# Pairwise bilinear interactions of embedded fields feeding a three-layer MLP

A Trainium2 kernel in raw Bass, and a series of changes to it. Each change is traced through the code, then its result is given.

The batch is cut into eight tiles of 128 rows; the Pool queue gathers 32 embedding rows per sample into one of two `emb` buffers. PE transposes the fields in groups of four, ACT and DVE split each transpose into a rounded part and a remainder in `split_t`, and SP copies these by DMA into one of four `twice_t` slots. The 496 pairs are worked in 42 blocks: PE multiplies into one of three `u_ps` slots, DVE multiplies by the other field into one of four `prod` slots, and ACT and DVE share the sums into `h0`. During the next tile, or after the last one, PE and ACT run the MLP on `h0` in four steps. Counting semaphores such as `u_ready`, `multiplied`, `summed_a`, `hi_done`, `lo_done` and `doubled` order every hand-over.

## The inputs

The reference program's inputs, by name, type and shape:

~~~text
dense_ctx: float32 [1024, 16]
ids: int32 [1024, 32]
tbl_0: float32 [12500, 64]
tbl_1: float32 [125000, 64]
tbl_2: float32 [1000, 64]
tbl_3: float32 [12500, 64]
tbl_4: float32 [12500, 64]
tbl_5: float32 [125000, 64]
tbl_6: float32 [12500, 64]
tbl_7: float32 [125000, 64]
tbl_8: float32 [1000, 64]
tbl_9: float32 [1000, 64]
tbl_10: float32 [1000, 64]
tbl_11: float32 [1000, 64]
tbl_12: float32 [1250, 64]
tbl_13: float32 [1000, 64]
tbl_14: float32 [1250, 64]
tbl_15: float32 [12500, 64]
tbl_16: float32 [1250, 64]
tbl_17: float32 [1000, 64]
tbl_18: float32 [12500, 64]
tbl_19: float32 [1250, 64]
tbl_20: float32 [12500, 64]
tbl_21: float32 [12500, 64]
tbl_22: float32 [1250, 64]
tbl_23: float32 [1000, 64]
tbl_24: float32 [1250, 64]
tbl_25: float32 [1250, 64]
tbl_26: float32 [1000, 64]
tbl_27: float32 [1000, 64]
tbl_28: float32 [1000, 64]
tbl_29: float32 [1000, 64]
tbl_30: float32 [1000, 64]
tbl_31: float32 [1000, 64]
W_top1: float32 [512, 512]
b_top1: float32 [512]
W_top2: float32 [512, 256]
b_top2: float32 [256]
W_top3: float32 [256, 1]
L0_rec_kernel: float32 [64, 496, 64]
~~~

## The kernel

This version passes the check below.

~~~python
from contextlib import ExitStack
import numpy as np
import concourse.bass as bass
from concourse import mybir
F32 = mybir.dt.float32
F32R = mybir.dt.float32r
I32 = mybir.dt.int32
ALU = mybir.AluOpType
ACT = mybir.ActivationFunctionType
AX_X = mybir.AxisListType.X
P = 128
FIELDS = 32
EMBED = 64
BATCH = 1024
DENSE = 16
HID1, HID2 = 512, 256
TILES = BATCH // P
PAIRS = FIELDS * (FIELDS - 1) // 2
BANK = 8
FULL = 2 * BANK
GROUP = 4
GROUPS = FIELDS // GROUP
AHEAD = 3
DSLOTS = AHEAD + 1
CHUNK = BANK
CHUNKS = PAIRS // CHUNK
KSLOTS = 4
USLOTS = 3
K_AHEAD = 3
def pair(j, i):
    return j * (j - 1) // 2 + i
def plan_blocks():
    groups = []
    for g in range(GROUPS):
        blocks = []
        for j in range(GROUP * g, GROUP * g + GROUP):
            if j == 0:
                continue
            if j > FULL:
                n = BANK if j - BANK <= FULL else FULL
                blocks += [[(j, 0, n)], [(j, n, j - n)]]
            elif blocks and sum(n for _, _, n in blocks[-1]) + j <= FULL:
                blocks[-1].append((j, 0, j))
            else:
                blocks.append([(j, 0, j)])
        groups.append(blocks)
    return groups
GROUP_BLOCKS = plan_blocks()
BLOCKS = [b for g in GROUP_BLOCKS for b in g]
NB = len(BLOCKS)
FIRST = [sum(len(b) for b in GROUP_BLOCKS[:g]) for g in range(GROUPS + 1)]
WIDTH = [sum(n for _, _, n in b) for b in BLOCKS]
START = [sum(WIDTH[:k]) for k in range(NB + 1)]
PSLOTS = 4
ACT_SHARE = 0.40
ON_ACT = [round(w * ACT_SHARE) for w in WIDTH]
assert NB % USLOTS == 0 and 2 * NB % PSLOTS == 0
def product_slot(u, k):
    return (u * NB + k) % PSLOTS
MLP_AT = {3: 0, 4: 1, 5: 2, 6: 3}
def chunks_for(k):
    return -(-START[min(k, NB - 1) + 1] // CHUNK)
def turn_block(g):
    return min(FIRST[g] + USLOTS, FIRST[g + 1]) - 1
def build(nc, ids, tables, k_pairs, dense, w1, b1, w2, b2, w3, ident, out):
    with ExitStack() as ctx:
        def sb(name, shape, dt=F32):
            return ctx.enter_context(nc.sbuf_tensor(name, shape, dt))
        def sem(name):
            return ctx.enter_context(nc.semaphore(name))
        k_split = sb("k_split", [P, PAIRS * EMBED], F32R)
        k_raw = sb("k_raw", [EMBED, KSLOTS, CHUNK * EMBED])
        emb = [sb(f"emb{u}", [P, FIELDS * EMBED]) for u in range(2)]
        split_t = sb("split_t", [P, 2, GROUP // 2, 2, P], F32R)
        twice_t = sb("twice_t", [P, DSLOTS, GROUP // 2, 2, 2, P], F32R)
        prod = sb("prod", [P, PSLOTS, FULL * EMBED])
        h0 = [sb(f"h0_{u}", [P, 512]) for u in range(2)]
        h0_t = sb("h0_t", [P, 4, P])
        h1_t = sb("h1_t", [P, 4, P])
        h2_t = sb("h2_t", [P, 2, P])
        y_row = sb("y_row", [1, P])
        w1_sb = sb("w1_sb", [P, 4, HID1])
        w2_sb = sb("w2_sb", [P, 4, HID2])
        w3_sb = sb("w3_sb", [P, 2])
        b1_sb = sb("b1_sb", [P, 4])
        b2_sb = sb("b2_sb", [P, 2])
        id_sb = sb("id_sb", [P, P])
        ids_all = sb("ids_all", [P, TILES, FIELDS], I32)
        ids_now = [sb(f"ids_now{u}", [P, FIELDS], I32) for u in range(2)]
        u_ps = [ctx.enter_context(nc.psum_tensor(f"u_ps{s}", [P, FULL * EMBED], F32)) for s in range(USLOTS)]
        t_ps = ctx.enter_context(nc.psum_tensor("t_ps", [P, 512], F32))[:, 0:GROUP // 2 * P].rearrange(
            "p (m b) -> p m b", b=P)
        mlp_ps = ctx.enter_context(nc.psum_tensor("mlp_ps", [P, 4, P], F32))
        ids_loaded = sem("ids_loaded")
        ids_copied = sem("ids_copied")
        id_loaded = sem("id_loaded")
        weights_loaded = sem("weights_loaded")
        dense_loaded = [sem(f"dense_loaded{u}") for u in range(2)]
        gathered = [[sem(f"gathered{u}_{g}") for g in range(GROUPS)] for u in range(2)]
        k_loaded = [sem(f"k_loaded{s}") for s in range(KSLOTS)]
        k_hi_done = sem("k_hi_done")
        k_lo_done = sem("k_lo_done")
        transposed = sem("transposed")
        hi_done = sem("hi_done")
        lo_done = sem("lo_done")
        doubled = [sem(f"doubled{s}") for s in range(DSLOTS)]
        u_ready = sem("u_ready")
        multiplied = sem("multiplied")
        summed_v = sem("summed_v")
        summed_a = sem("summed_a")
        mlp_mm = sem("mlp_mm")
        mlp_out = sem("mlp_out")
        stored = sem("stored")
        block = ctx.enter_context(nc.Block())
        @block.gpsimd
        def _(pool):
            pool.wait_ge(ids_loaded, 16)
            copies_register = pool.alloc_register("copies")
            def tile(t, u):
                copies = t + 1
                if not isinstance(t, int):
                    pool.reg_mov(copies_register, t + 1)
                    copies = pool.snap(copies_register)
                nc.gpsimd.tensor_copy(ids_now[u][:], ids_all[:, t, :]).then_inc(ids_copied, 1)
                pool.wait_ge(ids_loaded, 16)
                pool.wait_ge(ids_copied, copies)
                for f in range(FIELDS):
                    nc.gpsimd.indirect_dma_start(
                        emb[u][:, f * EMBED:(f + 1) * EMBED], None, tables[f],
                        bass.IndirectOffsetOnAxis(ap=ids_now[u][:, f:f + 1], axis=0),
                    ).then_inc(gathered[u][f // GROUP], 16)
            tile(0, 0)
            tile(1, 1)
            with pool.Fori(1, TILES // 2) as it:
                for u in range(2):
                    t = 2 * it + u
                    pool.wait_ge(multiplied, (t - 1) * NB)
                    tile(t, u)
        @block.sync
        def _(sp):
            sp.dma_start(ids_all[:], ids.rearrange("(t p) f -> p t f", p=P)).then_inc(ids_loaded, 16)
            sp.dma_start(id_sb[:], ident).then_inc(id_loaded, 16)
            def double(t, g):
                sp.wait_ge(lo_done, t * GROUPS + g + 1)
                for parity in range(2):
                    for half in range(2):
                        sp.dma_start(
                            twice_t[half * EMBED:(half + 1) * EMBED, g % DSLOTS, :, parity].bitcast(F32),
                            split_t[parity * EMBED:(parity + 1) * EMBED, g % 2].bitcast(F32),
                        ).then_inc(doubled[g % DSLOTS], 16)
            def load_dense(t, u):
                sp.dma_start(h0[u][:, PAIRS:], dense[bass.ts(t, P), :]).then_inc(dense_loaded[u], 16)
            def tile(t, u, last=False):
                for g in range(GROUPS):
                    if g + AHEAD < GROUPS:
                        double(t, g + AHEAD)
                    elif not last:
                        double(t + 1, g + AHEAD - GROUPS)
                    if g == 1:
                        load_dense(t, u)
            for g in range(AHEAD):
                double(0, g)
            sp.dma_start(w1_sb[:], w1.rearrange("(c p) n -> p c n", p=P)).then_inc(weights_loaded, 16)
            sp.dma_start(w2_sb[:], w2.rearrange("(c p) n -> p c n", p=P)).then_inc(weights_loaded, 16)
            sp.dma_start(w3_sb[:], w3).then_inc(weights_loaded, 16)
            sp.dma_start(b1_sb[:], b1).then_inc(weights_loaded, 16)
            sp.dma_start(b2_sb[:], b2).then_inc(weights_loaded, 16)
            tile(0, 0)
            with sp.Fori(1, TILES - 1, 2) as t1:
                for d in range(2):
                    tile(t1 + d, (1 + d) % 2)
            tile(TILES - 1, (TILES - 1) % 2, last=True)
            sp.wait_ge(stored, 16 * TILES)
        @block.scalar
        def _(act):
            act.sem_inc(mlp_out, 1)
            def load_k(c):
                act.dma_start(
                    k_raw[:, c % KSLOTS], k_pairs[:, c * CHUNK * EMBED:(c + 1) * CHUNK * EMBED],
                ).then_inc(k_loaded[c % KSLOTS], 16)
            k_next = [0]
            def round_k(upto):
                while k_next[0] < min(upto, CHUNKS):
                    c = k_next[0]
                    act.wait_ge(k_loaded[c % KSLOTS], 16 * (c // KSLOTS + 1))
                    nc.scalar.activation(
                        k_split[0:EMBED, c * CHUNK * EMBED:(c + 1) * CHUNK * EMBED], k_raw[:, c % KSLOTS], ACT.Copy,
                    ).then_inc(k_hi_done, 1)
                    if c >= 2 and c - 2 + KSLOTS < CHUNKS:
                        act.wait_ge(k_lo_done, c - 1)
                        load_k(c - 2 + KSLOTS)
                    k_next[0] += 1
            def round_group(t, g, reused=True):
                act.wait_ge(transposed, t * GROUPS + g + 1)
                if reused:
                    before = g - 2 if g >= 2 else g - 2 + GROUPS
                    turn = (t if g >= 2 else t - 1) * (GROUPS // DSLOTS) + before // DSLOTS
                    act.wait_ge(doubled[before % DSLOTS], 64 * (turn + 1))
                nc.scalar.activation(split_t[:, g % 2, :, 0], t_ps, ACT.Copy).then_inc(hi_done, 1)
            def sum_block(t, u, k):
                act.wait_ge(multiplied, t * NB + k + 1)
                for n in range(ON_ACT[k]):
                    product = prod[:, product_slot(u, k), n * EMBED:(n + 1) * EMBED]
                    last = nc.scalar.activation(product, product, ACT.Copy,
                                                accum_out=h0[u][:, START[k] + n:START[k] + n + 1])
                last.then_inc(summed_a, 1)
            def mlp_step(t, step):
                act.wait_ge(mlp_mm, 4 * t + step + 1)
                if step == 0:
                    last = nc.scalar.activation(h0_t[:], mlp_ps[:], ACT.Copy)
                elif step == 1:
                    for m in range(4):
                        last = nc.scalar.activation(h1_t[:, m], mlp_ps[:, m], ACT.Relu, bias=b1_sb[:, m:m + 1])
                elif step == 2:
                    for m in range(2):
                        last = nc.scalar.activation(h2_t[:, m], mlp_ps[:, m], ACT.Relu, bias=b2_sb[:, m:m + 1])
                else:
                    act.wait_ge(stored, 16 * t)
                    last = nc.scalar.activation(y_row[:], mlp_ps[0:1, 0], ACT.Copy)
                last.then_inc(mlp_out, 1)
                if step == 3:
                    act.wait_ge(mlp_out, 4 * t + 5)
                    act.dma_start(out[:, bass.ts(t, P)], y_row[:]).then_inc(stored, 16)
            def tile(t, u, first=False, last=False):
                for g in range(GROUPS):
                    if first:
                        round_k(chunks_for(FIRST[g] + K_AHEAD))
                    if not first and g in MLP_AT:
                        mlp_step(t - 1, MLP_AT[g])
                    for k in range(FIRST[g], FIRST[g + 1]):
                        if first:
                            round_k(chunks_for(k + K_AHEAD + 1))
                        if k == min(turn_block(g) + 1, FIRST[g + 1] - 1):
                            if g + AHEAD < GROUPS:
                                round_group(t, g + AHEAD)
                            elif not last:
                                round_group(t + 1, g + AHEAD - GROUPS)
                        sum_block(t, u, k)
            for c in range(KSLOTS):
                load_k(c)
            round_k(chunks_for(0))
            for g in range(AHEAD):
                round_group(0, g, reused=g >= 2)
            act.wait_ge(weights_loaded, 80)
            tile(0, 0, first=True)
            with act.Fori(1, TILES - 1, 2) as t1:
                for d in range(2):
                    tile(t1 + d, (1 + d) % 2)
            tile(TILES - 1, (TILES - 1) % 2, last=True)
            for step in range(4):
                mlp_step(TILES - 1, step)
        @block.vector
        def _(dve):
            k_next = [0]
            def split_k(upto):
                while k_next[0] < min(upto, CHUNKS):
                    c = k_next[0]
                    cols = slice(c * CHUNK * EMBED, (c + 1) * CHUNK * EMBED)
                    dve.wait_ge(k_hi_done, c + 1)
                    nc.vector.tensor_tensor(k_split[EMBED:P, cols], k_raw[:, c % KSLOTS],
                                            k_split[0:EMBED, cols].bitcast(F32), ALU.subtract).then_inc(k_lo_done, 1)
                    k_next[0] += 1
            def split_group(t, g):
                dve.wait_ge(hi_done, t * GROUPS + g + 1)
                nc.vector.tensor_tensor(split_t[:, g % 2, :, 1], t_ps,
                                        split_t[:, g % 2, :, 0].bitcast(F32), ALU.subtract).then_inc(lo_done, 1)
            def multiply(t, u, k):
                dve.wait_ge(u_ready, t * NB + k + 1)
                if k >= PSLOTS or not isinstance(t, int) or t > 0:
                    dve.wait_ge(summed_a, t * NB + k + 1 - PSLOTS)
                    dve.wait_ge(summed_v, t * NB + k + 1 - PSLOTS)
                product = prod[:, product_slot(u, k)]
                at = 0
                for j, i, n in BLOCKS[k]:
                    cols = slice(at * EMBED, (at + n) * EMBED)
                    last = nc.vector.tensor_tensor(product[:, cols], u_ps[k % USLOTS][:, cols],
                                                   emb[u][:, i * EMBED:(i + n) * EMBED], ALU.mult)
                    at += n
                last.then_inc(multiplied, 1)
            def sum_block(t, u, k):
                dve.wait_ge(multiplied, t * NB + k + 1)
                product = prod[:, product_slot(u, k), ON_ACT[k] * EMBED:WIDTH[k] * EMBED]
                nc.vector.tensor_reduce(h0[u][:, START[k] + ON_ACT[k]:START[k + 1]],
                                        product.rearrange("p (n e) -> p n e", e=EMBED), AX_X, ALU.add,
                                        ).then_inc(summed_v, 1)
            def tile(t, u, first=False, last=False):
                for g in range(GROUPS):
                    for k in range(FIRST[g], FIRST[g + 1]):
                        if first:
                            split_k(chunks_for(k + K_AHEAD))
                        if k == FIRST[g + 1] - 1:
                            if g + AHEAD < GROUPS:
                                split_group(t, g + AHEAD)
                            elif not last:
                                split_group(t + 1, g + AHEAD - GROUPS)
                        multiply(t, u, k)
                        if k > 0:
                            sum_block(t, u, k - 1)
                sum_block(t, u, NB - 1)
            split_k(chunks_for(0))
            for g in range(AHEAD):
                split_group(0, g)
            tile(0, 0, first=True)
            with dve.Fori(1, TILES - 1, 2) as t1:
                for d in range(2):
                    tile(t1 + d, (1 + d) % 2)
            tile(TILES - 1, (TILES - 1) % 2, last=True)
        @block.tensor
        def _(pe):
            def transpose_group(t, g, u):
                turn = (t // 2 if isinstance(t, int) else (t - u) // 2) + 1
                pe.wait_ge(gathered[u][g], 16 * GROUP * turn)
                if g > 0 or not isinstance(t, int) or t > 0:
                    pe.wait_ge(lo_done, t * GROUPS + g)
                for m in range(GROUP // 2):
                    f = GROUP * g + 2 * m
                    last = nc.tensor.transpose(t_ps[:, m], emb[u][:, f * EMBED:(f + 2) * EMBED], id_sb[:])
                last.then_inc(transposed, 1)
            def block_u(t, k):
                if k >= USLOTS or not isinstance(t, int) or t > 0:
                    pe.wait_ge(multiplied, t * NB + k + 1 - USLOTS)
                at = 0
                for j, i, n in BLOCKS[k]:
                    slot = j // GROUP % DSLOTS
                    done = 0
                    while done < n:
                        m = min(n - done, BANK - (at + done) % BANK)
                        dst = u_ps[k % USLOTS][:, (at + done) * EMBED:(at + done + m) * EMBED]
                        src = k_split[:, (pair(j, i) + done) * EMBED:(pair(j, i) + done + m) * EMBED]
                        for part in range(2):
                            last = nc.tensor.matmul(dst, twice_t[:, slot, j % GROUP // 2, j % 2, part], src,
                                                    start=(part == 0), stop=(part == 1))
                        done += m
                    at += n
                last.then_inc(u_ready, 1)
            def mlp_step(t, u, step):
                pe.wait_ge(mlp_out, 4 * t + step + 1)
                if step == 0:
                    pe.wait_ge(summed_v, (t + 1) * NB)
                    pe.wait_ge(summed_a, (t + 1) * NB)
                    turn = (t // 2 if isinstance(t, int) else (t - u) // 2) + 1
                    pe.wait_ge(dense_loaded[u], 16 * turn)
                    for c in range(4):
                        last = nc.tensor.transpose(mlp_ps[:, c], h0[u][:, c * P:(c + 1) * P], id_sb[:])
                elif step == 1:
                    for m in range(4):
                        for c in range(4):
                            last = nc.tensor.matmul(mlp_ps[:, m], w1_sb[:, c, m * P:(m + 1) * P], h0_t[:, c],
                                                    start=(c == 0), stop=(c == 3))
                elif step == 2:
                    for m in range(2):
                        for c in range(4):
                            last = nc.tensor.matmul(mlp_ps[:, m], w2_sb[:, c, m * P:(m + 1) * P], h1_t[:, c],
                                                    start=(c == 0), stop=(c == 3))
                else:
                    for c in range(2):
                        last = nc.tensor.matmul(mlp_ps[0:1, 0], w3_sb[:, c:c + 1], h2_t[:, c],
                                                start=(c == 0), stop=(c == 1))
                last.then_inc(mlp_mm, 1)
            def tile(t, u, first=False, last=False):
                for g in range(GROUPS):
                    if not first and g in MLP_AT:
                        mlp_step(t - 1, 1 - u, MLP_AT[g])
                    pe.wait_ge(doubled[g % DSLOTS], 64 * (t * (GROUPS // DSLOTS) + g // DSLOTS + 1))
                    for k in range(FIRST[g], FIRST[g + 1]):
                        if first:
                            pe.wait_ge(k_lo_done, chunks_for(k))
                        block_u(t, k)
                        if k == turn_block(g):
                            if g + AHEAD < GROUPS:
                                transpose_group(t, g + AHEAD, u)
                            elif not last:
                                transpose_group(t + 1, g + AHEAD - GROUPS, 1 - u)
            pe.wait_ge(id_loaded, 16)
            for g in range(AHEAD):
                transpose_group(0, g, 0)
            pe.wait_ge(weights_loaded, 80)
            tile(0, 0, first=True)
            with pe.Fori(1, TILES - 1, 2) as t1:
                for d in range(2):
                    tile(t1 + d, (1 + d) % 2)
            tile(TILES - 1, (TILES - 1) % 2, last=True)
            for step in range(4):
                mlp_step(TILES - 1, (TILES - 1) % 2, step)
def by_partition(v):
    return np.ascontiguousarray(np.asarray(v).reshape(-1, P).T)
def kernel(**inputs):
    import concourse.bacc as bacc
    from concourse.bass_utils import run_bass_kernel_spmd
    order = [i * (2 * FIELDS - i - 1) // 2 + j - i - 1 for j in range(FIELDS) for i in range(j)]
    w1 = np.asarray(inputs["W_top1"])
    k = np.asarray(inputs["L0_rec_kernel"])
    arrays = {
        "ids": np.asarray(inputs["ids"]),
        "k_pairs": np.ascontiguousarray(k[:, order, :]).reshape(EMBED, PAIRS * EMBED),
        "dense": np.asarray(inputs["dense_ctx"]),
        "w1": np.concatenate([w1[:PAIRS][order], w1[PAIRS:]], axis=0),
        "b1": by_partition(inputs["b_top1"]),
        "w2": np.asarray(inputs["W_top2"]),
        "b2": by_partition(inputs["b_top2"]),
        "w3": by_partition(inputs["W_top3"]),
        "ident": np.eye(P, dtype=np.float32),
    }
    for f in range(FIELDS):
        arrays[f"tbl_{f}"] = np.asarray(inputs[f"tbl_{f}"])
    nc = bacc.Bacc("TRN2", target_bir_lowering=False, num_devices=1)
    ap = {n: nc.dram_tensor(n, a.shape, mybir.dt.from_np(a.dtype), kind="ExternalInput").ap()
          for n, a in arrays.items()}
    out = nc.dram_tensor("out", (1, BATCH), F32, kind="ExternalOutput").ap()
    build(nc, ap["ids"], [ap[f"tbl_{f}"] for f in range(FIELDS)], ap["k_pairs"], ap["dense"],
          ap["w1"], ap["b1"], ap["w2"], ap["b2"], ap["w3"], ap["ident"], out)
    r = run_bass_kernel_spmd(nc, [arrays], core_ids=[0])
    return r.results[0]["out"].reshape(BATCH, 1)
~~~

## The check

Each version is built for the chip and then run in the instruction-level simulator with its race detector on. The run must end, and the outputs must be finite and agree with the reference within bounds. A version can fail by a data race (a PSUM bank conflict among them), a semaphore race, a deadlock, NaN or inf, wrong values, a read of memory that it has not written, or a refusal by the build. The simulator fills memory that was never written with NaN and refuses most reads of bytes that still belong to an earlier tile.

## Change 1, to the kernel above

~~~diff
--- before.py
+++ after.py
@@ -51,12 +51,13 @@
 FIRST = [sum(len(b) for b in GROUP_BLOCKS[:g]) for g in range(GROUPS + 1)]
 WIDTH = [sum(n for _, _, n in b) for b in BLOCKS]
 START = [sum(WIDTH[:k]) for k in range(NB + 1)]
-PSLOTS = 4
-ACT_SHARE = 0.40
-ON_ACT = [round(w * ACT_SHARE) for w in WIDTH]
-assert NB % USLOTS == 0 and 2 * NB % PSLOTS == 0
-def product_slot(u, k):
-    return (u * NB + k) % PSLOTS
+FULLS = [k for k in range(NB) if WIDTH[k] == FULL]
+ON_ACT = set(FULLS[1:13])
+NA = len(ON_ACT)
+NV = NB - NA
+A_INDEX = {k: n for n, k in enumerate(sorted(ON_ACT))}
+V_INDEX = {k: n for n, k in enumerate(k for k in range(NB) if k not in ON_ACT)}
+assert NB % USLOTS == 0 and NA % 2 == 0 and NV % 2 == 0
 MLP_AT = {3: 0, 4: 1, 5: 2, 6: 3}
 def chunks_for(k):
     return -(-START[min(k, NB - 1) + 1] // CHUNK)
@@ -73,7 +74,8 @@
         emb = [sb(f"emb{u}", [P, FIELDS * EMBED]) for u in range(2)]
         split_t = sb("split_t", [P, 2, GROUP // 2, 2, P], F32R)
         twice_t = sb("twice_t", [P, DSLOTS, GROUP // 2, 2, 2, P], F32R)
-        prod = sb("prod", [P, PSLOTS, FULL * EMBED])
+        prod_v = sb("prod_v", [P, 2, FULL * EMBED])
+        prod_a = sb("prod_a", [P, 2, FULL * EMBED])
         h0 = [sb(f"h0_{u}", [P, 512]) for u in range(2)]
         h0_t = sb("h0_t", [P, 4, P])
         h1_t = sb("h1_t", [P, 4, P])
@@ -199,8 +201,9 @@
                 nc.scalar.activation(split_t[:, g % 2, :, 0], t_ps, ACT.Copy).then_inc(hi_done, 1)
             def sum_block(t, u, k):
                 act.wait_ge(multiplied, t * NB + k + 1)
-                for n in range(ON_ACT[k]):
-                    product = prod[:, product_slot(u, k), n * EMBED:(n + 1) * EMBED]
+                s = A_INDEX[k] % 2
+                for n in range(WIDTH[k]):
+                    product = prod_a[:, s, n * EMBED:(n + 1) * EMBED]
                     last = nc.scalar.activation(product, product, ACT.Copy,
                                                 accum_out=h0[u][:, START[k] + n:START[k] + n + 1])
                 last.then_inc(summed_a, 1)
@@ -230,12 +233,13 @@
                     for k in range(FIRST[g], FIRST[g + 1]):
                         if first:
                             round_k(chunks_for(k + K_AHEAD + 1))
-                        if k == min(turn_block(g) + 1, FIRST[g + 1] - 1):
+                        if k in ON_ACT:
+                            sum_block(t, u, k)
+                        if k == turn_block(g):
                             if g + AHEAD < GROUPS:
                                 round_group(t, g + AHEAD)
                             elif not last:
                                 round_group(t + 1, g + AHEAD - GROUPS)
-                        sum_block(t, u, k)
             for c in range(KSLOTS):
                 load_k(c)
             round_k(chunks_for(0))
@@ -266,10 +270,16 @@
                                         split_t[:, g % 2, :, 0].bitcast(F32), ALU.subtract).then_inc(lo_done, 1)
             def multiply(t, u, k):
                 dve.wait_ge(u_ready, t * NB + k + 1)
-                if k >= PSLOTS or not isinstance(t, int) or t > 0:
-                    dve.wait_ge(summed_a, t * NB + k + 1 - PSLOTS)
-                    dve.wait_ge(summed_v, t * NB + k + 1 - PSLOTS)
-                product = prod[:, product_slot(u, k)]
+                if k in ON_ACT:
+                    a = A_INDEX[k]
+                    if a >= 2 or not isinstance(t, int) or t > 0:
+                        dve.wait_ge(summed_a, t * NA + a - 1)
+                    product = prod_a[:, a % 2]
+                else:
+                    v = V_INDEX[k]
+                    if v >= 2 or not isinstance(t, int) or t > 0:
+                        dve.wait_ge(summed_v, t * NV + v - 1)
+                    product = prod_v[:, v % 2]
                 at = 0
                 for j, i, n in BLOCKS[k]:
                     cols = slice(at * EMBED, (at + n) * EMBED)
@@ -279,11 +289,12 @@
                 last.then_inc(multiplied, 1)
             def sum_block(t, u, k):
                 dve.wait_ge(multiplied, t * NB + k + 1)
-                product = prod[:, product_slot(u, k), ON_ACT[k] * EMBED:WIDTH[k] * EMBED]
-                nc.vector.tensor_reduce(h0[u][:, START[k] + ON_ACT[k]:START[k + 1]],
+                product = prod_v[:, V_INDEX[k] % 2, 0:WIDTH[k] * EMBED]
+                nc.vector.tensor_reduce(h0[u][:, START[k]:START[k] + WIDTH[k]],
                                         product.rearrange("p (n e) -> p n e", e=EMBED), AX_X, ALU.add,
                                         ).then_inc(summed_v, 1)
             def tile(t, u, first=False, last=False):
+                pending = None
                 for g in range(GROUPS):
                     for k in range(FIRST[g], FIRST[g + 1]):
                         if first:
@@ -294,9 +305,13 @@
                             elif not last:
                                 split_group(t + 1, g + AHEAD - GROUPS)
                         multiply(t, u, k)
-                        if k > 0:
-                            sum_block(t, u, k - 1)
-                sum_block(t, u, NB - 1)
+                        if pending is not None:
+                            sum_block(t, u, pending)
+                            pending = None
+                        if k not in ON_ACT:
+                            pending = k
+                if pending is not None:
+                    sum_block(t, u, pending)
             split_k(chunks_for(0))
             for g in range(AHEAD):
                 split_group(0, g)
@@ -336,8 +351,8 @@
             def mlp_step(t, u, step):
                 pe.wait_ge(mlp_out, 4 * t + step + 1)
                 if step == 0:
-                    pe.wait_ge(summed_v, (t + 1) * NB)
-                    pe.wait_ge(summed_a, (t + 1) * NB)
+                    pe.wait_ge(summed_v, (t + 1) * NV)
+                    pe.wait_ge(summed_a, (t + 1) * NA)
                     turn = (t // 2 if isinstance(t, int) else (t - u) // 2) + 1
                     pe.wait_ge(dense_loaded[u], 16 * turn)
                     for c in range(4):
~~~

The change gives each block's summation whole to one engine, with twelve or fewer full-width blocks on ACT, and replaces `prod` by two-slot buffers `prod_v` and `prod_a`. Two things are to be checked: whether `multiply` writes a slot of `prod_a` or `prod_v` only after `summed_a` or `summed_v` shows its earlier block summed, and whether ACT's `round_group` after `sum_block` is reached before `split_group` needs `hi_done`.

`FULLS` is the nine blocks 11, 27, 28, 30, 32, 34, 36, 38 and 40. `ON_ACT` takes the last eight, so `NA` is 8 and `NV` is 34; both are even, and slot parity carries from tile to tile. ACT block `a` shares its slot with `a - 2`, whose sum is increment `t * NA + a - 1` of `summed_a`, the very count `multiply` awaits. `summed_v` follows the same arithmetic, and `pending` puts the reduce of `v - 2` ahead of multiply `v` on DVE. Each tile adds 8 and 34, as `mlp_step` expects.

PE transposes after block `turn_block(g)`, whose `block_u` needs multiplies only through group `g - 1`. ACT has sums ahead of `round_group` only in groups 6 and 7: blocks 27 and 28, then 34 and 36. DVE's `split_group` stands at 33 and 41, behind the multiplies those sums await. In the first tile, `round_k` at block `k` awaits at most `chunks_for(k + 4) - 2` remainders; a block is at most 16 pairs wide and raises `chunks_for` by two at most, so `split_k` at `k` covers that before `split_group`. No ring of waits forms.

Verdict: it passes the check.

Result: the version passed the check.

## Change 2, on top of change 1

~~~diff
--- before.py
+++ after.py
@@ -37,8 +37,7 @@
             if j == 0:
                 continue
             if j > FULL:
-                n = BANK if j - BANK <= FULL else FULL
-                blocks += [[(j, 0, n)], [(j, n, j - n)]]
+                blocks += [[(j, 0, FULL)], [(j, FULL, j - FULL)]]
             elif blocks and sum(n for _, _, n in blocks[-1]) + j <= FULL:
                 blocks[-1].append((j, 0, j))
             else:
@@ -117,15 +116,9 @@
         @block.gpsimd
         def _(pool):
             pool.wait_ge(ids_loaded, 16)
-            copies_register = pool.alloc_register("copies")
             def tile(t, u):
-                copies = t + 1
-                if not isinstance(t, int):
-                    pool.reg_mov(copies_register, t + 1)
-                    copies = pool.snap(copies_register)
                 nc.gpsimd.tensor_copy(ids_now[u][:], ids_all[:, t, :]).then_inc(ids_copied, 1)
-                pool.wait_ge(ids_loaded, 16)
-                pool.wait_ge(ids_copied, copies)
+                pool.wait_ge(ids_copied, t + 1)
                 for f in range(FIELDS):
                     nc.gpsimd.indirect_dma_start(
                         emb[u][:, f * EMBED:(f + 1) * EMBED], None, tables[f],
@@ -154,10 +147,15 @@
                 sp.dma_start(h0[u][:, PAIRS:], dense[bass.ts(t, P), :]).then_inc(dense_loaded[u], 16)
             def tile(t, u, last=False):
                 for g in range(GROUPS):
-                    if g + AHEAD < GROUPS:
-                        double(t, g + AHEAD)
+                    ahead = g + AHEAD
+                    if g >= 1:
+                        sp.wait_ge(u_ready, t * NB + FIRST[g])
+                    if ahead < GROUPS:
+                        double(t, ahead)
                     elif not last:
-                        double(t + 1, g + AHEAD - GROUPS)
+                        double(t + 1, ahead - GROUPS)
+                    if g == 0:
+                        continue
                     if g == 1:
                         load_dense(t, u)
             for g in range(AHEAD):
~~~

The change splits long rows at `FULL`, waits on `ids_copied` for `t + 1` directly without the register or second `ids_loaded` wait, and adds `u_ready` waits before `double`. Two things are to be checked: whether the `u_ready` count SP awaits is always reachable before PE needs the `twice_t` slots still to be filled, and whether the `ids_copied` wait still orders each gather after its `ids_now` copy.

At step `g` SP awaits `u_ready` of `t * NB + FIRST[g]`, which means that PE has finished groups 0 to `g - 1`. Those blocks read `twice_t` slots filled by `double` up to group `g - 1`, while SP has already issued doubles through group `g + 2`. The work feeding those blocks reaches at most `round_group` of group `g + 2`, which awaits the double of group `g`, also issued. PE first needs group `g + 3` three groups later. So each awaited count is reachable.

The copy into `ids_now[u]` adds one to `ids_copied` per tile, so `t + 1` is reached only once tile `t`'s copy has completed, and the gathers stand behind that wait. The dropped `ids_loaded` wait repeats the one at the head of the Pool stream. Reuse of `ids_now[u]` still stands behind `multiplied`.

Splitting at `FULL` keeps `NB` at 42 and gives sixteen full blocks. `FULLS[1:13]` is twelve, so `NA` is 12 and `NV` 30, both even, and the slot waits in `multiply` keep their arithmetic. ACT's sums before `round_group` end at blocks 12, 20, 28 and 34; the splits stand at 17, 25, 33 and 41.

Verdict: it passes the check.

Result: the version passed the check.

## Change 3, on top of change 1

~~~diff
--- before.py
+++ after.py
@@ -37,8 +37,7 @@
             if j == 0:
                 continue
             if j > FULL:
-                n = BANK if j - BANK <= FULL else FULL
-                blocks += [[(j, 0, n)], [(j, n, j - n)]]
+                blocks += [[(j, 0, FULL)], [(j, FULL, j - FULL)]]
             elif blocks and sum(n for _, _, n in blocks[-1]) + j <= FULL:
                 blocks[-1].append((j, 0, j))
             else:
@@ -228,6 +227,10 @@
                 for g in range(GROUPS):
                     if first:
                         round_k(chunks_for(FIRST[g] + K_AHEAD))
+                    if g + AHEAD < GROUPS:
+                        round_group(t, g + AHEAD)
+                    elif not last:
+                        round_group(t + 1, g + AHEAD - GROUPS)
                     if not first and g in MLP_AT:
                         mlp_step(t - 1, MLP_AT[g])
                     for k in range(FIRST[g], FIRST[g + 1]):
@@ -235,11 +238,6 @@
                             round_k(chunks_for(k + K_AHEAD + 1))
                         if k in ON_ACT:
                             sum_block(t, u, k)
-                        if k == turn_block(g):
-                            if g + AHEAD < GROUPS:
-                                round_group(t, g + AHEAD)
-                            elif not last:
-                                round_group(t + 1, g + AHEAD - GROUPS)
             for c in range(KSLOTS):
                 load_k(c)
             round_k(chunks_for(0))
~~~

The change splits long rows at `FULL` and moves ACT's `round_group` from `turn_block(g)` to the start of each group, ahead of `mlp_step` and the block sums. Two things are to be checked: whether PE can reach the `transposed` count that `round_group` awaits without ACT's later work in that group, and whether the `doubled` wait still protects `split_t` from being overwritten before its copies finish.

PE transposes for `round_group` after block `turn_block(g)`, which is at most `FIRST[g] + 2`. `block_u` there awaits `multiplied` of at most `t * NB + FIRST[g]`, so it needs only multiplies of groups before `g`. The transpose also awaits `lo_done` through group `g + 2`, a split that DVE makes before group `g` and that a `round_group` already ahead in ACT's stream feeds. Any ACT sums those multiplies await belong to earlier blocks, already ahead in ACT's stream. PE's `mlp_step` in group `g` awaits an `mlp_out` that ACT raised one step earlier, also ahead. In the first tile PE needs `chunks_for(FIRST[g] + 2)` remainders at most; DVE makes them by block `FIRST[g] - 1` (for group 0, whose `turn_block` is 0, by `split_k(chunks_for(0))` ahead of the tile), from chunks that `round_k(chunks_for(FIRST[g] + K_AHEAD))` has rounded before `round_group`.

`round_group` for group `G` writes `split_t[:, G % 2, :, 0]`, last copied by the double of `G - 2`. Each double issues four DMAs of 16, so `64 * (turn + 1)` is its full count; the Trainium skill, "DMA: Bandwidth & Descriptors", says that the full 16 means all data has landed. That double needs a split made two groups earlier, so it is reachable as well.

Splitting at `FULL` makes `NA` 12 and `NV` 30, both even, and the `prod_a` and `prod_v` waits hold.

Verdict: it passes the check.

Result: the version passed the check.
